# Inverse-transform tail of the Fourier MLP kernel: four-channel chunks, a three-slot ring for the split sums, and alternating PSUM banks for the final products

A Trainium2 kernel in raw Bass, reviewed for correctness before it was run.

## The reference

~~~python
import numpy as np
import jax
import jax.numpy as jnp
def _softmax(x, axis=-1):
    return jax.nn.softmax(x, axis=axis)
def _gelu(x):
    return jax.nn.gelu(x, approximate=True)
def _silu(x):
    return jax.nn.silu(x)
def _sigmoid(x):
    return jax.nn.sigmoid(x)
def _layernorm(x, axis=-1, eps=1e-5):
    m = jnp.mean(x, axis=axis, keepdims=True)
    v = jnp.var(x, axis=axis, keepdims=True)
    return (x - m) / jnp.sqrt(v + eps)
def _scatter_add(tgt, idx, src, axis=0):
    return tgt.at[idx].add(src)
def _segment_sum(src, seg, n):
    return jax.ops.segment_sum(src, seg, n)
kernel_name = 'mk_conv_seq_d1_conv_nhwc768_1b4fcf'
def setup_inputs(seed: int = 0):
    np.random.seed(seed)
    _w = jnp.asarray
    def _rec_inputs():
        import jax
        import jax.numpy as jnp
        _gk = jax.random.key(seed)
        x = -4.65e-05 + 0.9999 * jax.random.normal(jax.random.fold_in(_gk, 1), (4, 128, 128, 768), jnp.float32)
        return x
    x = _rec_inputs()
    def _L0_conv_setup():
        import jax, jax.numpy as jnp
        import numpy as np
        HIDDEN = 768
        NUM_BLOCKS = 8
        BLOCK = HIDDEN // NUM_BLOCKS
        FACTOR = 1
        LAMBDA = 0.01
        SCALE = 0.02
        def _softshrink(v, lam):
            return jnp.sign(v) * jnp.maximum(jnp.abs(v) - lam, 0.0)
        key = jax.random.key(seed)
        k0, k1, k2, k3, k4 = jax.random.split(key, 5)
        B, H, W, C = (4, 128, 128, HIDDEN)
        x = jax.random.normal(k0, (B, H, W, C), dtype=jnp.float32)
        w1 = SCALE * jax.random.normal(k1, (2, NUM_BLOCKS, BLOCK, BLOCK * FACTOR), dtype=jnp.float32)
        b1 = SCALE * jax.random.normal(k2, (2, NUM_BLOCKS, BLOCK * FACTOR), dtype=jnp.float32)
        w2 = SCALE * jax.random.normal(k3, (2, NUM_BLOCKS, BLOCK * FACTOR, BLOCK), dtype=jnp.float32)
        b2 = SCALE * jax.random.normal(k4, (2, NUM_BLOCKS, BLOCK), dtype=jnp.float32)
        return {'x': x, 'w1': w1, 'b1': b1, 'w2': w2, 'b2': b2}
    _L0_conv_all = _L0_conv_setup()
    _L0_conv_in = {k: v for k, v in _L0_conv_all.items() if k in ('w1', 'b1', 'w2', 'b2', )}
    del _L0_conv_all
    return {
        "x": x,
        "L0_conv_w1": _L0_conv_in["w1"],
        "L0_conv_b1": _L0_conv_in["b1"],
        "L0_conv_w2": _L0_conv_in["w2"],
        "L0_conv_b2": _L0_conv_in["b2"],
    }
def reference(x, L0_conv_w1, L0_conv_b1, L0_conv_w2, L0_conv_b2):
    import jax
    import jax.numpy as jnp
    def _L0_conv_ref(x, w1, b1, w2, b2):
        import jax, jax.numpy as jnp
        import numpy as np
        HIDDEN = 768
        NUM_BLOCKS = 8
        BLOCK = HIDDEN // NUM_BLOCKS
        FACTOR = 1
        LAMBDA = 0.01
        SCALE = 0.02
        def _softshrink(v, lam):
            return jnp.sign(v) * jnp.maximum(jnp.abs(v) - lam, 0.0)
        bias = x
        dtype = x.dtype
        B, H, W, C = x.shape
        xf = jnp.fft.rfft2(x.astype(jnp.float32), axes=(1, 2), norm='ortho')
        xf = xf.reshape(B, H, W // 2 + 1, NUM_BLOCKS, BLOCK)
        xr, xi = (xf.real, xf.imag)
        o1r = jax.nn.relu(jnp.einsum('bhwni,nio->bhwno', xr, w1[0]) - jnp.einsum('bhwni,nio->bhwno', xi, w1[1]) + b1[0])
        o1i = jax.nn.relu(jnp.einsum('bhwni,nio->bhwno', xi, w1[0]) + jnp.einsum('bhwni,nio->bhwno', xr, w1[1]) + b1[1])
        o2r = jnp.einsum('bhwni,nio->bhwno', o1r, w2[0]) - jnp.einsum('bhwni,nio->bhwno', o1i, w2[1]) + b2[0]
        o2i = jnp.einsum('bhwni,nio->bhwno', o1i, w2[0]) + jnp.einsum('bhwni,nio->bhwno', o1r, w2[1]) + b2[1]
        o = jnp.stack([o2r, o2i], axis=-1)
        o = _softshrink(o, LAMBDA)
        xc = jax.lax.complex(o[..., 0], o[..., 1]).reshape(B, H, W // 2 + 1, C)
        out = jnp.fft.irfft2(xc, s=(H, W), axes=(1, 2), norm='ortho')
        return out.astype(dtype) + bias
    def _gn(v, G=32, eps=1e-5):
        B_, H_, W_, C_ = v.shape
        g = v.reshape(B_, H_, W_, G, C_ // G)
        m = jnp.mean(g, axis=(1, 2, 4), keepdims=True)
        s = jnp.var(g, axis=(1, 2, 4), keepdims=True)
        return ((g - m) / jnp.sqrt(s + eps)).reshape(v.shape)
    def _ln_c(v, eps=1e-6):
        m = jnp.mean(v, axis=-1, keepdims=True)
        s = jnp.var(v, axis=-1, keepdims=True)
        return (v - m) / jnp.sqrt(s + eps)
    def _ln_t(v, eps=1e-5):
        m = jnp.mean(v, axis=-1, keepdims=True)
        s = jnp.var(v, axis=-1, keepdims=True)
        return (v - m) / jnp.sqrt(s + eps)
    def _to_tokens(v):
        B_, H_, W_, C_ = v.shape
        return v.reshape(B_, H_ * W_, C_)
    def _from_tokens(t, like):
        return t.reshape(like.shape)
    x = _L0_conv_ref(x, L0_conv_w1, L0_conv_b1, L0_conv_w2, L0_conv_b2)
    return x
_drawn_inputs = setup_inputs
def setup_inputs(seed=0):
    import zlib
    import numpy as np
    out = dict(_drawn_inputs(seed))
    spreads = {}
    factors = {'L0_conv_b1': 8.0}
    for name, (base, spread) in spreads.items():
        noise = np.random.default_rng([zlib.crc32(name.encode()), seed]).standard_normal(out[name].shape)
        drawn = base * np.exp(spread * noise) if base else spread * noise
        out[name] = jnp.asarray(drawn.astype(out[name].dtype))
    for name, factor in factors.items():
        out[name] = (out[name] * factor).astype(out[name].dtype)
    return out
~~~

## The kernel before

This version passed the check below.

~~~python
from contextlib import ExitStack
import numpy as np
import concourse.bass as bass
from concourse import mybir
F32 = mybir.dt.float32
F32R = mybir.dt.float32r
ALU = mybir.AluOpType
ACT = mybir.ActivationFunctionType
IMAGES, SIZE, HIDDEN, BLOCKS = 4, 128, 768, 8
BLOCK = HIDDEN // BLOCKS
UNITS = IMAGES * BLOCKS
HALF = SIZE // 2
LAMBDA = 0.01
FW_EVEN, FW_ODD, FH, IH, FLIP_RE, FLIP_IM, IW_COS, IW_SIN = (slice(SIZE * i, SIZE * (i + 1)) for i in range(8))
STEPS = [(0, HALF)] + [(k, k + 1) for k in range(1, HALF - 1, 2)] + [(HALF - 1,)]
NS = len(STEPS)
FLIP_AT = 6
A_SLOTS = 4
NA = SIZE // A_SLOTS
E_CHANNELS = 4
NE = BLOCK // E_CHANNELS
CHUNK = 12
NQ = BLOCK // CHUNK
EQ = CHUNK // E_CHANNELS
F_SLOTS = [(0, HALF // 2 + 1), (HALF // 2 + 1, HALF + 1), (HALF + 1, SIZE - HALF // 2 + 1), (SIZE - HALF // 2 + 1, SIZE)]
FQ = len(F_SLOTS)
NF = NQ * FQ
PIECES = [(1, 16), (17, 32), (33, 48), (49, HALF - 1)]
ROWS = [[(0, 17), (112, 128)], [(17, 33), (96, 112)], [(33, 49), (80, 96)], [(49, 80)]]
NP = len(PIECES)
FOLD_ROWS = 8
NFOLD = 2 * NP
NROWS = sum(map(len, ROWS))
A_ORDER = [g for i in range(NA // 2) for g in (i, NA - 1 - i)]
SEGMENTS = [(0, 0, BLOCK, 0, 0), (0, BLOCK, SIZE, 1, 0), (1, 0, HALF, 1, SIZE - BLOCK), (1, HALF, SIZE, 0, 0),
            (2, 0, BLOCK - HALF, 0, HALF), (2, BLOCK - HALF, SIZE, 1, 0)]
W2_COLUMNS = [0, 0, 2 * BLOCK, 4 * BLOCK, 6 * BLOCK, 6 * BLOCK]
NEGATED = [(BLOCK, SIZE, 0), (0, HALF, 2 * BLOCK), (BLOCK - HALF, HALF, 6 * BLOCK), (HALF, SIZE, 6 * BLOCK)]
def constants():
    k = np.arange(SIZE)
    cos = np.cos(2 * np.pi * np.outer(k, k) / SIZE)
    sin = np.sin(2 * np.pi * np.outer(k, k) / SIZE)
    kw = np.arange(1, HALF)
    even = np.zeros((SIZE, SIZE))
    even[:, 0], even[:, 1] = cos[:, 0], cos[:, HALF]
    even[:, 2::2], even[:, 3::2] = cos[:, kw], -sin[:, kw]
    odd = np.zeros((SIZE, SIZE))
    odd[:, 0:-2:2], odd[:, 1:-2:2] = sin[:, kw], cos[:, kw]
    odd[:, -2], odd[:, -1] = cos[:, 0], cos[:, HALF]
    fh = np.concatenate([cos[:HALF + 1], sin[HALF + 1:]])
    fh[[0, HALF]] /= 2
    ih = np.concatenate([cos[:, :HALF + 1], -sin[:, HALF + 1:]], axis=1)
    iw_cos, iw_sin = np.zeros((SIZE, SIZE)), np.zeros((SIZE, SIZE))
    iw_cos[0], iw_cos[1] = cos[0], cos[HALF]
    iw_sin[0], iw_sin[1] = -cos[0], -cos[HALF]
    iw_cos[2::2], iw_cos[3::2] = 2 * cos[kw], -2 * sin[kw]
    iw_sin[2::2], iw_sin[3::2] = -2 * sin[kw], -2 * cos[kw]
    flip = np.eye(SIZE)[(-k) % SIZE]
    scale = 1.0 / SIZE
    parts = [even * scale, odd * scale, fh, ih, (np.eye(SIZE) + flip) / 2, (np.eye(SIZE) - flip) / 2,
             iw_cos * scale, iw_sin * scale]
    return np.concatenate(parts, axis=1).astype(np.float32)
def fourier_mlp(nc, x, w1, b1, w2, b2, dft, out):
    with ExitStack() as ctx:
        def sb(name, shape, dtype=F32):
            return ctx.enter_context(nc.sbuf_tensor(name, shape, dtype))
        def sem(name):
            return ctx.enter_context(nc.semaphore(name))
        xs = [sb(f"x{i}", [SIZE, SIZE, BLOCK]) for i in range(2)]
        spectrum = sb("spectrum", [SIZE, (SIZE + 2) * SIZE])
        U = spectrum[:, :].rearrange("p (j s) -> p j s", s=SIZE)
        mixed = [sb(f"mixed{i}", [SIZE, 2, 2 * BLOCK]) for i in range(2)]
        hidden = [sb(f"hidden{i}", [SIZE, 3, SIZE]) for i in range(2)]
        biased = [sb(f"biased{i}", [SIZE, 4, BLOCK]) for i in range(2)]
        clipped = [sb(f"clipped{i}", [SIZE, 4, BLOCK]) for i in range(2)]
        real_kw = sb("real_kw", [SIZE, 4, BLOCK])
        sums_high, sums_low = (sb(f"sums_{x}", [SIZE, SIZE, CHUNK], F32R) for x in ("high", "low"))
        doubled = sb("doubled", [SIZE, FOLD_ROWS, BLOCK])
        mats = sb("mats", [SIZE, 6 * SIZE])
        iw_high, iw_low = (sb(f"iw_{x}", [SIZE, 2, SIZE], F32R) for x in ("high", "low"))
        w1t = [sb(f"w1t{i}", [BLOCK, 3 * BLOCK]) for i in range(2)]
        w2t = [sb(f"w2t{i}", [SIZE, 8 * BLOCK]) for i in range(2)]
        b1t = [sb(f"b1t{i}", [SIZE, 3]) for i in range(2)]
        b2t = [sb(f"b2t{i}", [SIZE, 4, BLOCK]) for i in range(2)]
        psum = ctx.enter_context(nc.psum_tensor("psum", [SIZE, 8, 512], F32))
        def bank(i, p=SIZE, n=512):
            return psum[0:p, i, 0:n]
        def bank_a(g):
            return bank(4 + g % 4, BLOCK)
        def bank_b(s):
            return bank(s % 2, SIZE, 4 * BLOCK).rearrange("p (k y) -> p k y", k=2)
        def bank_c(s):
            return bank(2 + s % 2, SIZE, 3 * SIZE).rearrange("p (t y) -> p t y", t=3)
        def bank_d(s):
            return bank(4 + s % 2, SIZE, 4 * BLOCK)
        bank_flip = bank(6, SIZE, 2 * BLOCK).rearrange("p (k c) -> p k c", k=2)
        def bank_e(e):
            return bank(4 + e % 4).rearrange("p (c h) -> p h c", h=SIZE)
        def bank_f(j):
            lo, hi = F_SLOTS[j]
            return bank(j, SIZE, (hi - lo) * CHUNK).rearrange("p (h c) -> p h c", c=CHUNK)
        x_loaded = [[sem(f"x_loaded{i}_{p}") for p in range(NP)] for i in range(2)]
        x_folded = [sem(f"x_folded{i}") for i in range(2)]
        x_stored = [sem(f"x_stored{i}") for i in range(2)]
        w_loaded = [sem(f"w_loaded{i}") for i in range(2)]
        W_LOADS = 1 + 3 * len(SEGMENTS) + 2
        mats_loaded, iw_loaded = sem("mats_loaded"), sem("iw_loaded")
        iw_split = sem("iw_split")
        padding_set = sem("padding_set")
        w_negated = sem("w_negated")
        u_zeroed = sem("u_zeroed")
        a_done, a_copied = sem("a_done"), sem("a_copied")
        b_done, b_copied = sem("b_done"), sem("b_copied")
        c_done, relu_done = sem("c_done"), sem("relu_done")
        d_done, bias_added, clip_done, shrunk = sem("d_done"), sem("bias_added"), sem("clip_done"), sem("shrunk")
        flip_done, flip_copied = sem("flip_done"), sem("flip_copied")
        e_done, high_copied, low_copied = sem("e_done"), sem("high_copied"), sem("low_copied")
        f_done, f_added = sem("f_done"), sem("f_added")
        pool_steps, dve_sums = sem("pool_steps"), sem("dve_sums")
        unfold_even, unfolded = sem("unfold_even"), sem("unfolded")
        block = ctx.enter_context(nc.Block())
        PAIRS = UNITS // 2
        PER_IMAGE = BLOCKS // 2
        def channels(m, par):
            return bass.ds((m % PER_IMAGE) * (2 * BLOCK) + par * BLOCK, BLOCK)
        def pixels(t, m, par):
            return t[m // PER_IMAGE].rearrange("h w c -> w h c")[:, :, channels(m, par)]
        def mirrored(t, lo, hi):
            return t[:, SIZE - hi:SIZE - lo + 1, :][:, ::-1, :]
        def tiles(s):
            return 3 if len(STEPS[s]) == 2 else 2
        @block.sync
        def _(sp):
            def load_x(m, par):
                src = pixels(x, m, par)
                for p, rows in enumerate(ROWS):
                    for lo, hi in rows:
                        sp.dma_start(xs[par][:, lo:hi, :], src[:, lo:hi, :]).then_inc(x_loaded[par][p], 16)
            def load_w(m, par):
                blk = (m % PER_IMAGE) * 2 + par
                def put(dst, src):
                    sp.dma_start(dst, src).then_inc(w_loaded[par], 16)
                put(w1t[par][:, BLOCK:].rearrange("p (r o) -> p r o", r=2), w1[:, blk].rearrange("r i o -> i r o"))
                for (tile, lo, hi, r, c), col in zip(SEGMENTS, W2_COLUMNS):
                    rows = slice(c, c + hi - lo)
                    for half in range(2):
                        put(w2t[par][lo:hi, col + half * BLOCK:col + (half + 1) * BLOCK], w2[half ^ r, blk, rows])
                    with nc.allow_non_contiguous_dma(reason="a bias on each partition"):
                        put(b1t[par][lo:hi, tile:tile + 1], b1[r, blk, rows].unsqueeze(1))
                for k in range(2):
                    put(b2t[par][:, 2 * k:2 * k + 2], b2[:, blk].partition_broadcast(SIZE))
            def store(m, par):
                dst = pixels(out, m, par)
                for i, rows in enumerate(ROWS):
                    sp.wait_ge(unfolded, (m * 2 + par) * NP + (i + 1))
                    for lo, hi in rows:
                        sp.dma_start(dst[:, lo:hi, :], xs[par][:, lo:hi, :]).then_inc(x_stored[par], 16)
            sp.dma_start(mats[:, :], dft[:, 0:6 * SIZE]).then_inc(mats_loaded, 16)
            sp.dma_start(biased[0][:, :, :].rearrange("p a b -> p (a b)")[:, 0:2 * SIZE],
                         dft[:, 6 * SIZE:]).then_inc(iw_loaded, 16)
            load_x(0, 0)
            load_w(0, 0)
            load_x(0, 1)
            load_w(0, 1)
            with sp.Fori(0, PAIRS - 1) as m:
                for par in range(2):
                    store(m, par)
                    sp.wait_ge(x_stored[par], (m + 1) * (16 * NROWS))
                    load_x(m + 1, par)
                    load_w(m + 1, par)
            for par in range(2):
                store(PAIRS - 1, par)
            for par in range(2):
                sp.wait_ge(x_stored[par], PAIRS * 16 * NROWS)
        @block.gpsimd
        def _(pool):
            def fold(m, par):
                t = xs[par]
                steps = (m * 2 + par - 1) * (2 * NFOLD)
                for i in range(NFOLD):
                    lo, hi = i * FOLD_ROWS + 1, min((i + 1) * FOLD_ROWS, HALF - 1)
                    if i % 2 == 0:
                        pool.wait_ge(x_loaded[par][i // 2], (m + 1) * (16 * len(ROWS[i // 2])))
                    up, down, twice = t[:, lo:hi + 1, :], mirrored(t, lo, hi), doubled[:, 0:hi + 1 - lo]
                    if i > 0:
                        pool.wait_ge(x_folded[par], m * NFOLD + i)
                    pool.tensor_tensor(twice, down, down, ALU.add).then_inc(pool_steps, 1)
                    pool.tensor_tensor(up, up, down, ALU.add).then_inc(pool_steps, 1)
                    ends = t[:, 0:1] if i == 0 else t[:, HALF:HALF + 1]
                    if i in (0, NFOLD - 1):
                        pool.tensor_tensor(ends, ends, ends, ALU.add)
                    pool.wait_ge(pool_steps, steps + 2 * (i + 1))
                    pool.tensor_tensor(down, up, twice, ALU.subtract).then_inc(x_folded[par], 1)
            fold(0, 1)
            with pool.Fori(1, PAIRS) as m:
                for par in range(2):
                    pool.wait_ge(x_folded[1 - par], (m + par) * NFOLD)
                    fold(m, par)
        @block.scalar
        def _(act):
            with act.Fori(0, PAIRS) as m:
                for par in range(2):
                    n = m * 2 + par
                    for i, g in enumerate(A_ORDER):
                        act.wait_ge(a_done, n * NA + (i + 1))
                        src = bank_a(i).rearrange("p (s j) -> p j s", s=A_SLOTS)
                        lo = g * A_SLOTS
                        if lo < HALF:
                            last = act.activation(U[0:BLOCK, 0:SIZE, lo:lo + A_SLOTS], src, ACT.Copy)
                        elif lo == HALF:
                            act.activation(U[0:BLOCK, 0:SIZE, lo:lo + 1], src[:, :, 0:1], ACT.Copy)
                            last = act.activation(U[0:BLOCK, 2:SIZE + 2, lo + 1:lo + A_SLOTS], src[:, :, 1:], ACT.Copy)
                        else:
                            last = act.activation(U[0:BLOCK, 2:SIZE + 2, lo:lo + A_SLOTS], src, ACT.Copy)
                        last.then_inc(a_copied, 1)
                    act.wait_ge(w_loaded[par], (m + 1) * W_LOADS * 16)
                    for s in range(NS + 1):
                        if s < NS:
                            k = len(STEPS[s])
                            act.wait_ge(b_done, n * NS + (s + 1))
                            act.activation(mixed[s % 2][:, 0:k], bank_b(s)[:, 0:k], ACT.Copy).then_inc(b_copied, 1)
                        if s > 0:
                            t = s - 1
                            act.wait_ge(c_done, n * NS + (t + 1))
                            for tile in range(tiles(t)):
                                last = act.activation(hidden[t % 2][:, tile], bank_c(t)[:, tile], ACT.Relu,
                                                      bias=b1t[par][:, tile:tile + 1])
                            last.then_inc(relu_done, 1)
                        if s == FLIP_AT + 1:
                            act.wait_ge(flip_done, n + 1)
                            act.activation(U[:, 0:2, 0:BLOCK], bank_flip, ACT.Copy).then_inc(flip_copied, 1)
                    for e in range(NE):
                        if e % EQ == 0 and e > 0:
                            act.wait_ge(f_done, n * NF + (e // EQ) * FQ)
                        act.wait_ge(e_done, n * NE + (e + 1))
                        c = (e % EQ) * E_CHANNELS
                        act.activation(sums_high[:, :, c:c + E_CHANNELS], bank_e(e), ACT.Copy).then_inc(high_copied, 1)
        @block.vector
        def _(dve):
            for t in w2t:
                dve.memset(t[HALF:SIZE, 2 * BLOCK:4 * BLOCK], 0.0).then_inc(padding_set, 1)
                dve.memset(t[0:HALF, 4 * BLOCK:6 * BLOCK], 0.0).then_inc(padding_set, 1)
            iw = biased[0][:, :, :].rearrange("p a b -> p (a b)")[:, 0:2 * SIZE].rearrange("p (a b) -> p a b", a=2)
            dve.wait_ge(iw_loaded, 16)
            dve.tensor_copy(iw_high[:, :, :], iw).then_inc(iw_split, 1)
            dve.wait_ge(iw_split, 1)
            dve.tensor_tensor(iw_low[:, :, :], iw, iw_high[:, :, :], ALU.subtract).then_inc(iw_split, 1)
            t = xs[0]
            for i, (lo, hi) in enumerate(PIECES):
                up, down = t[:, lo:hi + 1, :], mirrored(t, lo, hi)
                dve.wait_ge(x_loaded[0][i], 16 * len(ROWS[i]))
                dve.tensor_tensor(up, up, down, ALU.add).then_inc(dve_sums, 1)
                ends = t[:, 0:1] if i == 0 else t[:, HALF:HALF + 1]
                if i in (0, NP - 1):
                    dve.tensor_tensor(ends, ends, ends, ALU.add)
                dve.wait_ge(dve_sums, i + 1)
                dve.scalar_tensor_tensor(down, down, -2.0, up, op0=ALU.mult, op1=ALU.add).then_inc(x_folded[0], 2)
            with dve.Fori(0, PAIRS) as m:
                for par in range(2):
                    n = m * 2 + par
                    t = xs[par]
                    dve.memset(U[0:BLOCK, SIZE:SIZE + 2, 0:HALF + 1], 0.0).then_inc(u_zeroed, 1)
                    dve.memset(U[0:BLOCK, 0:2, HALF + 1:SIZE], 0.0).then_inc(u_zeroed, 1)
                    dve.wait_ge(w_loaded[par], (m + 1) * W_LOADS * 16)
                    w1_im = slice(0, BLOCK)
                    dve.tensor_scalar(w1t[par][:, w1_im], w1t[par][:, 2 * BLOCK:], -1.0, None,
                                      ALU.mult).then_inc(w_negated, 1)
                    for lo, hi, col in NEGATED:
                        part = w2t[par][lo:hi, col:col + BLOCK]
                        dve.tensor_scalar(part, part, -1.0, None, ALU.mult).then_inc(w_negated, 1)
                    for s, kws in enumerate(STEPS):
                        rows = 2 * len(kws)
                        v, c = biased[s % 2][:, 0:rows], clipped[s % 2][:, 0:rows]
                        dve.wait_ge(d_done, n * NS + (s + 1))
                        dve.tensor_tensor(v, bank_d(s).rearrange("p (k c) -> p k c", c=BLOCK)[:, 0:rows],
                                          b2t[par][:, 0:rows], ALU.add).then_inc(bias_added, 1)
                        dve.wait_ge(bias_added, n * NS + (s + 1))
                        dve.tensor_scalar(c, v, LAMBDA, -LAMBDA, ALU.min, ALU.max).then_inc(clip_done, 1)
                        dve.wait_ge(clip_done, n * NS + (s + 1))
                        dst = real_kw[:, :, :] if s == 0 else U[:, 2 * kws[0]:2 * kws[0] + rows, 0:BLOCK]
                        dve.tensor_tensor(dst, v, c, ALU.subtract).then_inc(shrunk, 1)
                    for q in range(NQ + 1):
                        if q < NQ:
                            for e in range(q * EQ, (q + 1) * EQ):
                                dve.wait_ge(high_copied, n * NE + (e + 1))
                                c = (e % EQ) * E_CHANNELS
                                part = slice(c, c + E_CHANNELS)
                                dve.tensor_tensor(sums_low[:, :, part], bank_e(e), sums_high[:, :, part],
                                                  ALU.subtract).then_inc(low_copied, 1)
                        if q > 0:
                            c = (q - 1) * CHUNK
                            for j, (lo, hi) in enumerate(F_SLOTS):
                                dve.wait_ge(f_done, n * NF + ((q - 1) * FQ + j + 1))
                                part = t[:, lo:hi, c:c + CHUNK]
                                dve.scalar_tensor_tensor(part, part, 0.5, bank_f(j), op0=ALU.mult,
                                                         op1=ALU.add).then_inc(f_added, 1)
                    dve.wait_ge(f_added, n * NF + NF)
                    for lo, hi in PIECES:
                        dve.tensor_tensor(t[:, lo:hi + 1, :], t[:, lo:hi + 1, :], mirrored(t, lo, hi),
                                          ALU.add).then_inc(unfold_even, 1)
                    for i, (lo, hi) in enumerate(PIECES):
                        dve.wait_ge(unfold_even, n * NP + (i + 1))
                        dve.scalar_tensor_tensor(mirrored(t, lo, hi), mirrored(t, lo, hi), -2.0, t[:, lo:hi + 1, :],
                                                 op0=ALU.mult, op1=ALU.add).then_inc(unfolded, 1)
        @block.tensor
        def _(pe):
            def mat(columns):
                return mats[:, columns]
            def stage_a(m, par, n):
                for at, g in enumerate(A_ORDER):
                    if at % (NA // NP) == 0:
                        pe.wait_ge(x_folded[par], m * NFOLD + 2 * (at // (NA // NP) + 1))
                    if at >= 4:
                        pe.wait_ge(a_copied, n * NA + (at - 3))
                    for i in range(A_SLOTS):
                        slot = g * A_SLOTS + i
                        last = pe.matmul(bank_a(at)[:, i * SIZE:(i + 1) * SIZE], xs[par][:, slot, :],
                                         mat(FW_EVEN if slot <= HALF else FW_ODD), start=True, stop=True)
                    last.then_inc(a_done, 1)
            def stage_b(par, n, s):
                if s == 0:
                    pe.wait_ge(w_negated, (n + 1) * (1 + len(NEGATED)))
                    pe.wait_ge(u_zeroed, n * 2 + 2)
                    pe.wait_ge(a_copied, n * NA + NA)
                    pe.wait_ge(f_added, n * NF)
                if s >= 2:
                    pe.wait_ge(b_copied, n * NS + (s - 1))
                for k, kw in enumerate(STEPS[s]):
                    re, im = (kw // HALF, SIZE + kw // HALF) if kw % HALF == 0 else (2 * kw, 2 * kw + 1)
                    pe.matmul(bank_b(s)[:, k], U[0:BLOCK, re], w1t[par][:, BLOCK:], start=True, stop=False)
                    last = pe.matmul(bank_b(s)[:, k], U[0:BLOCK, im], w1t[par][:, :2 * BLOCK], start=False, stop=True)
                last.then_inc(b_done, 1)
            def stage_c(n, s):
                pe.wait_ge(b_copied, n * NS + (s + 1))
                if s >= 2:
                    pe.wait_ge(relu_done, n * NS + (s - 1))
                flat = mixed[s % 2][:, :, :].rearrange("p k y -> p (k y)")
                for tile in range(tiles(s)):
                    last = pe.matmul(bank_c(s)[:, tile], flat[:, tile * SIZE:(tile + 1) * SIZE], mat(FH),
                                     start=True, stop=True)
                last.then_inc(c_done, 1)
            def stage_d(par, n, s):
                pe.wait_ge(relu_done, n * NS + (s + 1))
                if s >= 2:
                    pe.wait_ge(bias_added, n * NS + (s - 1))
                one, both = 2 * BLOCK, len(STEPS[s]) * 2 * BLOCK
                h, w, sums_d = hidden[s % 2], w2t[par], bank_d(s)
                pe.matmul(sums_d[:, 0:both], h[:, 1], w[:, one:one + both], start=True, stop=False)
                last = pe.matmul(sums_d[:, 0:one], h[:, 0], w[:, 0:one], start=False, stop=both == one)
                if both > one:
                    last = pe.matmul(sums_d[:, one:both], h[:, 2], w[:, 3 * one:], start=False, stop=True)
                last.then_inc(d_done, 1)
            def flip(n):
                pe.wait_ge(shrunk, n * NS + 1)
                pe.matmul(bank_flip, mat(FLIP_RE), real_kw[:, 0::2], start=True, stop=False)
                pe.matmul(bank_flip, mat(FLIP_IM), real_kw[:, 1::2], start=False, stop=True).then_inc(flip_done, 1)
            def stage_e(n, q):
                if q == 0:
                    pe.wait_ge(shrunk, n * NS + NS)
                    pe.wait_ge(flip_copied, n + 1)
                for e in range(q * EQ, (q + 1) * EQ):
                    if e >= 4:
                        pe.wait_ge(low_copied, n * NE + (e - 3))
                    for i in range(E_CHANNELS):
                        c = e * E_CHANNELS + i
                        last = pe.matmul(bank_e(e)[:, :, i], U[:, 0:SIZE, c], mat(IH),
                                         start=True, stop=True)
                    last.then_inc(e_done, 1)
            def stage_f(n, q):
                pe.wait_ge(low_copied, n * NE + (q + 1) * EQ)
                for j, (lo, hi) in enumerate(F_SLOTS):
                    if q > 0:
                        pe.wait_ge(f_added, n * NF + ((q - 1) * FQ + j + 1))
                    kind = j // 2
                    high, low = sums_high[:, lo:hi, :], sums_low[:, lo:hi, :]
                    pe.matmul(bank_f(j), iw_high[:, kind], high, start=True, stop=False)
                    pe.matmul(bank_f(j), iw_high[:, kind], low, start=False, stop=False)
                    pe.matmul(bank_f(j), iw_low[:, kind], high, start=False, stop=True).then_inc(f_done, 1)
            pe.wait_ge(iw_split, 2)
            pe.wait_ge(mats_loaded, 16)
            pe.wait_ge(padding_set, 2 * len(w2t))
            with pe.Fori(0, PAIRS) as m:
                for par in range(2):
                    n = m * 2 + par
                    stage_a(m, par, n)
                    for s in range(NS + 2):
                        if s < NS:
                            stage_b(par, n, s)
                        if 1 <= s <= NS:
                            stage_c(n, s - 1)
                        if s >= 2:
                            stage_d(par, n, s - 2)
                        if s == FLIP_AT:
                            flip(n)
                    for q in range(NQ + 1):
                        if q < NQ:
                            stage_e(n, q)
                        if q > 0:
                            stage_f(n, q - 1)
INPUTS = ["x", "L0_conv_w1", "L0_conv_b1", "L0_conv_w2", "L0_conv_b2"]
def kernel(**inputs):
    import concourse.bacc as bacc
    from concourse.bass_utils import run_bass_kernel_spmd
    nc = bacc.Bacc("TRN2", target_bir_lowering=False, num_devices=1)
    arrays = {name: np.ascontiguousarray(inputs[name]) for name in INPUTS}
    arrays["dft"] = constants()
    args = [nc.dram_tensor(name, a.shape, F32, kind="ExternalInput").ap() for name, a in arrays.items()]
    out = nc.dram_tensor("out", arrays["x"].shape, F32, kind="ExternalOutput").ap()
    fourier_mlp(nc, *args, out)
    result = run_bass_kernel_spmd(nc, [arrays], core_ids=[0])
    return result.results[0]["out"]
~~~

## The change

The inverse-height transform (stage E) and inverse-width transform (stage F) used to exchange twelve-channel chunks through a single pair of SBUF buffers, so ScalarE had to wait for each chunk's products before refilling. The chunk is now four channels, one PSUM bank of stage E output. `sums_high` and `sums_low` become rings of three slots, and stage F trails stage E by two chunks. Stage F writes two banks per chunk and alternates between banks 0-1 and 2-3, so TensorE, ScalarE and VectorE can work on different chunks at once.

~~~diff
--- before.py
+++ after.py
@@ -16,14 +16,13 @@
 NS = len(STEPS)
 FLIP_AT = 6
 A_SLOTS = 4
 NA = SIZE // A_SLOTS
-E_CHANNELS = 4
-NE = BLOCK // E_CHANNELS
-CHUNK = 12
+CHUNK = 4
 NQ = BLOCK // CHUNK
-EQ = CHUNK // E_CHANNELS
-F_SLOTS = [(0, HALF // 2 + 1), (HALF // 2 + 1, HALF + 1), (HALF + 1, SIZE - HALF // 2 + 1), (SIZE - HALF // 2 + 1, SIZE)]
+RING = 3
+LAG = RING - 1
+F_SLOTS = [(0, HALF + 1), (HALF + 1, SIZE)]
 FQ = len(F_SLOTS)
 NF = NQ * FQ
 PIECES = [(1, 16), (17, 32), (33, 48), (49, HALF - 1)]
 ROWS = [[(0, 17), (112, 128)], [(17, 33), (96, 112)], [(33, 49), (80, 96)], [(49, 80)]]
@@ -73,9 +72,9 @@
         hidden = [sb(f"hidden{i}", [SIZE, 3, SIZE]) for i in range(2)]
         biased = [sb(f"biased{i}", [SIZE, 4, BLOCK]) for i in range(2)]
         clipped = [sb(f"clipped{i}", [SIZE, 4, BLOCK]) for i in range(2)]
         real_kw = sb("real_kw", [SIZE, 4, BLOCK])
-        sums_high, sums_low = (sb(f"sums_{x}", [SIZE, SIZE, CHUNK], F32R) for x in ("high", "low"))
+        sums_high, sums_low = (sb(f"sums_{x}", [SIZE, RING, SIZE, CHUNK], F32R) for x in ("high", "low"))
         doubled = sb("doubled", [SIZE, FOLD_ROWS, BLOCK])
         mats = sb("mats", [SIZE, 6 * SIZE])
         iw_high, iw_low = (sb(f"iw_{x}", [SIZE, 2, SIZE], F32R) for x in ("high", "low"))
         w1t = [sb(f"w1t{i}", [BLOCK, 3 * BLOCK]) for i in range(2)]
@@ -93,13 +92,13 @@
             return bank(2 + s % 2, SIZE, 3 * SIZE).rearrange("p (t y) -> p t y", t=3)
         def bank_d(s):
             return bank(4 + s % 2, SIZE, 4 * BLOCK)
         bank_flip = bank(6, SIZE, 2 * BLOCK).rearrange("p (k c) -> p k c", k=2)
-        def bank_e(e):
-            return bank(4 + e % 4).rearrange("p (c h) -> p h c", h=SIZE)
-        def bank_f(j):
+        def bank_e(q):
+            return bank(4 + q % 4).rearrange("p (c h) -> p h c", h=SIZE)
+        def bank_f(q, j):
             lo, hi = F_SLOTS[j]
-            return bank(j, SIZE, (hi - lo) * CHUNK).rearrange("p (h c) -> p h c", c=CHUNK)
+            return bank(FQ * (q % 2) + j, SIZE, (hi - lo) * CHUNK).rearrange("p (h c) -> p h c", c=CHUNK)
         x_loaded = [[sem(f"x_loaded{i}_{p}") for p in range(NP)] for i in range(2)]
         x_folded = [sem(f"x_folded{i}") for i in range(2)]
         x_stored = [sem(f"x_stored{i}") for i in range(2)]
         w_loaded = [sem(f"w_loaded{i}") for i in range(2)]
@@ -228,14 +227,11 @@
                             last.then_inc(relu_done, 1)
                         if s == FLIP_AT + 1:
                             act.wait_ge(flip_done, n + 1)
                             act.activation(U[:, 0:2, 0:BLOCK], bank_flip, ACT.Copy).then_inc(flip_copied, 1)
-                    for e in range(NE):
-                        if e % EQ == 0 and e > 0:
-                            act.wait_ge(f_done, n * NF + (e // EQ) * FQ)
-                        act.wait_ge(e_done, n * NE + (e + 1))
-                        c = (e % EQ) * E_CHANNELS
-                        act.activation(sums_high[:, :, c:c + E_CHANNELS], bank_e(e), ACT.Copy).then_inc(high_copied, 1)
+                    for q in range(NQ):
+                        act.wait_ge(e_done, n * NQ + (q + 1))
+                        act.activation(sums_high[:, q % RING], bank_e(q), ACT.Copy).then_inc(high_copied, 1)
         @block.vector
         def _(dve):
             for t in w2t:
                 dve.memset(t[HALF:SIZE, 2 * BLOCK:4 * BLOCK], 0.0).then_inc(padding_set, 1)
@@ -278,22 +274,19 @@
                         dve.tensor_scalar(c, v, LAMBDA, -LAMBDA, ALU.min, ALU.max).then_inc(clip_done, 1)
                         dve.wait_ge(clip_done, n * NS + (s + 1))
                         dst = real_kw[:, :, :] if s == 0 else U[:, 2 * kws[0]:2 * kws[0] + rows, 0:BLOCK]
                         dve.tensor_tensor(dst, v, c, ALU.subtract).then_inc(shrunk, 1)
-                    for q in range(NQ + 1):
+                    for q in range(NQ + LAG):
                         if q < NQ:
-                            for e in range(q * EQ, (q + 1) * EQ):
-                                dve.wait_ge(high_copied, n * NE + (e + 1))
-                                c = (e % EQ) * E_CHANNELS
-                                part = slice(c, c + E_CHANNELS)
-                                dve.tensor_tensor(sums_low[:, :, part], bank_e(e), sums_high[:, :, part],
-                                                  ALU.subtract).then_inc(low_copied, 1)
-                        if q > 0:
-                            c = (q - 1) * CHUNK
+                            dve.wait_ge(high_copied, n * NQ + (q + 1))
+                            dve.tensor_tensor(sums_low[:, q % RING], bank_e(q), sums_high[:, q % RING],
+                                              ALU.subtract).then_inc(low_copied, 1)
+                        if q >= LAG:
+                            c = (q - LAG) * CHUNK
                             for j, (lo, hi) in enumerate(F_SLOTS):
-                                dve.wait_ge(f_done, n * NF + ((q - 1) * FQ + j + 1))
+                                dve.wait_ge(f_done, n * NF + ((q - LAG) * FQ + (j + 1)))
                                 part = t[:, lo:hi, c:c + CHUNK]
-                                dve.scalar_tensor_tensor(part, part, 0.5, bank_f(j), op0=ALU.mult,
+                                dve.scalar_tensor_tensor(part, part, 0.5, bank_f(q - LAG, j), op0=ALU.mult,
                                                          op1=ALU.add).then_inc(f_added, 1)
                     dve.wait_ge(f_added, n * NF + NF)
                     for lo, hi in PIECES:
                         dve.tensor_tensor(t[:, lo:hi + 1, :], t[:, lo:hi + 1, :], mirrored(t, lo, hi),
@@ -357,26 +350,22 @@
             def stage_e(n, q):
                 if q == 0:
                     pe.wait_ge(shrunk, n * NS + NS)
                     pe.wait_ge(flip_copied, n + 1)
-                for e in range(q * EQ, (q + 1) * EQ):
-                    if e >= 4:
-                        pe.wait_ge(low_copied, n * NE + (e - 3))
-                    for i in range(E_CHANNELS):
-                        c = e * E_CHANNELS + i
-                        last = pe.matmul(bank_e(e)[:, :, i], U[:, 0:SIZE, c], mat(IH),
-                                         start=True, stop=True)
-                    last.then_inc(e_done, 1)
+                if q >= 4:
+                    pe.wait_ge(low_copied, n * NQ + (q - 3))
+                for i in range(CHUNK):
+                    last = pe.matmul(bank_e(q)[:, :, i], U[:, 0:SIZE, q * CHUNK + i], mat(IH), start=True, stop=True)
+                last.then_inc(e_done, 1)
             def stage_f(n, q):
-                pe.wait_ge(low_copied, n * NE + (q + 1) * EQ)
+                pe.wait_ge(low_copied, n * NQ + (q + 1))
                 for j, (lo, hi) in enumerate(F_SLOTS):
-                    if q > 0:
-                        pe.wait_ge(f_added, n * NF + ((q - 1) * FQ + j + 1))
-                    kind = j // 2
-                    high, low = sums_high[:, lo:hi, :], sums_low[:, lo:hi, :]
-                    pe.matmul(bank_f(j), iw_high[:, kind], high, start=True, stop=False)
-                    pe.matmul(bank_f(j), iw_high[:, kind], low, start=False, stop=False)
-                    pe.matmul(bank_f(j), iw_low[:, kind], high, start=False, stop=True).then_inc(f_done, 1)
+                    if q >= 2:
+                        pe.wait_ge(f_added, n * NF + ((q - 2) * FQ + (j + 1)))
+                    high, low = sums_high[:, q % RING, lo:hi], sums_low[:, q % RING, lo:hi]
+                    pe.matmul(bank_f(q, j), iw_high[:, j], high, start=True, stop=False)
+                    pe.matmul(bank_f(q, j), iw_high[:, j], low, start=False, stop=False)
+                    pe.matmul(bank_f(q, j), iw_low[:, j], high, start=False, stop=True).then_inc(f_done, 1)
             pe.wait_ge(iw_split, 2)
             pe.wait_ge(mats_loaded, 16)
             pe.wait_ge(padding_set, 2 * len(w2t))
             with pe.Fori(0, PAIRS) as m:
@@ -391,13 +380,13 @@
                         if s >= 2:
                             stage_d(par, n, s - 2)
                         if s == FLIP_AT:
                             flip(n)
-                    for q in range(NQ + 1):
+                    for q in range(NQ + LAG):
                         if q < NQ:
                             stage_e(n, q)
-                        if q > 0:
-                            stage_f(n, q - 1)
+                        if q >= LAG:
+                            stage_f(n, q - LAG)
 INPUTS = ["x", "L0_conv_w1", "L0_conv_b1", "L0_conv_w2", "L0_conv_b2"]
 def kernel(**inputs):
     import concourse.bacc as bacc
     from concourse.bass_utils import run_bass_kernel_spmd
~~~

## The check

The check is the build for the chip, then a run in the instruction-level simulator with its race detector on. The run must end, and the outputs must be finite and agree with the reference within bounds. The ways it can end:

A. it passes
B. a data race: two accesses to the same memory (SBUF, PSUM or DRAM) that nothing orders, a PSUM bank conflict among them
C. a semaphore race: a wait that different increments can meet, or an increment or clear that is not ordered with a wait and can change what the wait sees
D. deadlock or hang: instructions wait on each other for ever, whether the build finds the cycle, the simulator stops, or the run times out
E. NaN or inf turns up in an output or on the way
F. wrong values: finite, but they differ from the reference by more than the check allows
G. a read of memory that was never written or still holds another tile's data, or an access out of bounds
H. the build refuses the kernel: no space, an operand or instruction that the hardware rules do not allow, or a check of the builder such as low-precision accumulation
I. the chip stops the program with an error

## The review, before the run

**Ring slots of `sums_high` and `sums_low`.** This place deserves the least trust, because the explicit `act.wait_ge(f_done, ...)` is gone. ScalarE refills slot `q % RING` after only `act.wait_ge(e_done, n * NQ + (q + 1))`. The previous reader of that slot is `stage_f(n, q - 3)`.

TensorE runs `stage_e(n, q)` and then `stage_f(n, q - LAG)` with `LAG = 2`: e0, e1, e2 f0, e3 f1, e4 f2. So f(q-3) is issued in trip q-1, just before e(q). The Trainium skill's TensorE page says matmuls start and complete in program order, so the `e_done` increment of e(q) follows every read of f(q-3). For q=3, e3 comes after f0.

The passing version already relies on this pattern. `hidden[t % 2]` is rewritten after `c_done`, and its reader d(t-2) is ordered only by standing earlier on TensorE. The race detector accepted that.

- VectorE's write of `sums_low[:, q % RING]` waits `high_copied` q+1, which follows e(q) and therefore f(q-3). Safe.
- VectorE's read of `sums_high` in low(q) must precede ScalarE's refill q+3. f(q) waits `low_copied` q+1 and precedes e(q+3). Safe.
- Across units, slot 0 was last used at q=21. All of `stage_f(n, 21..23)` precede the next unit's e0. Safe.

**Stage E banks, `4 + q % 4`.** e(q) overwrites the bank of q-4. The wait `low_copied >= n*NQ + (q - 3)` means low(q-4) has finished, and low(q-4) itself waited for ScalarE's copy. At q<4, the `shrunk`, `flip_copied` and earlier `a_copied` waits cover the users of banks 4 to 7. The next unit's stage A reuses banks 4-7 without a wait for `at < 4`, but f(23) has already waited for all 24 `low_copied`.

**Stage F banks, `FQ * (q % 2) + j`.** These are banks 0-3. f(q, j) overwrites the bank of (q-2, j), and `f_added >= n*NF + ((q - 2) * FQ + (j + 1))` names exactly that read. For q<2 the earlier users are stages B and C, closed because every stage D waited `relu_done`. The next unit's stage B waits `f_added >= n * NF`. `f_done` and `f_added` are counted and waited for bank by bank, so no bank is shared unordered.

**Counts.** NQ=24, FQ=2, NF=48. Per unit there are 24 increments each of `e_done`, `high_copied` and `low_copied`, and 48 each of `f_done` and `f_added`. VectorE's last trip, q=25, waits `f_done` n*48+48. The unfold waits `n * NF + NF`. `f_done` peaks at 1536, below the 5376 that `w_loaded` already reaches. Each of these semaphores is incremented by one engine in order, so no wait can be met by the wrong increment.

**Deadlock.** In trip q TensorE needs low(q-4), low(q-2) and f_added(q-4). VectorE produces these in trips q-4 and q-2, where it needs at most f_done(q-4), issued in TensorE trip q-2. ScalarE waits only on `e_done`. There is no cycle.

**Shapes and space.** `bank_e` is [128,128,4], 512 floats, which fills one bank. `bank_f` is 65*4=260 or 63*4=252 floats, within a bank. `sums_high[:, q % RING, lo:hi]` is a contiguous [128,65,4] or [128,63,4]. Each ring takes 3*128*4*4 = 6144 bytes per partition, as the old buffer did. No use of `NE`, `EQ` or `E_CHANNELS` remains.

**Values.** The old `kind = j // 2` mapped rows 0-64 to 0 and 65-127 to 1; the new slots make `j` that index. Channel `q * CHUNK + i` covers 0-95, and VectorE's `c = (q - LAG) * CHUNK` matches. The three split products keep the same operands and `start`/`stop` flags, each group in its own bank. Every slot is written before stage F reads it.

**`U` and `xs`.** The next memset and stage A copies of `U` follow the last `f_done` and `a_done`, both after e(23). The `xs` updates are disjoint by channel or, within a chunk, by the rows of `F_SLOTS`, and `f_added` gates the unfold.

A 93%, B 3%, C 0.5%, D 1%, E 0.3%, F 1%, G 0.4%, H 0.7%, I 0.1%.

Forecast: A

## The result

The version passed the check.

## Why

**Slots of the two rings.** ScalarE writes `sums_high[:, q % RING]` after only `act.wait_ge(e_done, n * NQ + (q + 1))`; the old wait on `f_done` is gone. TensorE's program order replaces it. Each trip issues `stage_e(n, q)` and then `stage_f(n, q - LAG)`, so f(q-3) runs in trip q-1, ahead of e(q). The trips read e0, e1, e2 f0, e3 f1. The increment of e3 therefore stands behind f0's reads of slot 0.

The Trainium skill's TensorE page says matmuls start and complete in program order. The earlier passing version leans on the same order: `hidden[t % 2]` is refilled after `c_done`, while d(t-2) is ordered only by standing earlier on TensorE.

VectorE needs `sums_high` until low(q) is finished. f(q) waits `low_copied` to n * NQ + (q + 1) and precedes e(q+3), so the refill waits for that read too. `sums_low` is refilled after `high_copied`, which follows e(q) and thus f(q-3).

Without the `f_done` wait, this issue order needs at least LAG + 1 slots. With two slots and the same lag, f(q-2) would stand behind e(q), and ScalarE could overwrite its input: a race (not run).

**Stage E banks, 4 + q % 4.** `pe.wait_ge(low_copied, n * NQ + (q - 3))` asks for low(0) to low(q-4), the last reader of the bank. The wait is already implied: f(q-3), which stands ahead of e(q) on TensorE, waits `low_copied` to n * NQ + (q - 2). In the first four trips, `shrunk`, `flip_copied` and the earlier `a_copied` wait close the older readers.

**Stage F banks, FQ * (q % 2) + j.** Chunks q and q-2 share a pair. `pe.wait_ge(f_added, n * NF + ((q - 2) * FQ + (j + 1)))` counts exactly the VectorE read of (q-2, j). A wait one chunk older would open a race (not run). Across units, stage B waits `f_added` to n * NF, which, as before the change, includes banks 2 and 3 before stage C reaches them.

**Progress.** f(q-2) in trip q needs low(q-2) and f_added of chunk q-4. VectorE supplies both in its own trip q-2, where it needs ScalarE's copy of e(q-2) and the products f(q-4). TensorE issued e(q-2) and f(q-4) in its trip q-2. ScalarE waits on `e_done` alone in this loop.

**Values.** 24 chunks of four cover channels 0 to 95, once each. `F_SLOTS` has two slots, rows 0-64 and 65-127, so `j` takes the part of the old `j // 2` when it picks `iw_high[:, j]`. A bank holds at most 65 * 4 = 260 floats for stage F and 512 for stage E.

The pass agrees with all of this but isolates no single wait. It does not show which waits are strictly needed, and no timing is shown.

## On a chip

The code guards each reused PSUM bank with a semaphore before another engine touches it, as the Trainium skill's PSUM page asks, and TensorE's completion order comes from the skill's TensorE page. No run on a chip is shown, so the real rounding of the F32R split products and any speed gain stay open.

## The review in hindsight

The forecast was right. The deciding step was to take the removed `f_done` wait as the main suspect and look for what stood in its place: "f(q-3) is issued in trip q-1, just before e(q)". It listed the first trips, then supported the argument with `hidden[t % 2]`, which the earlier passing version orders in the same way.

It also closed the less obvious half of the ring: VectorE's read of `sums_high` against ScalarE's refill three chunks later, through the `low_copied` wait in f(q). The bank arguments named the exact chunk behind each count, both inside a unit and at its ends. The checks of counts, capacity and the `kind` index agree with the code.

## What to carry to other kernels

When a change removes a buffer-free wait from a software pipeline, look for a later instruction of the reader's engine that the writer still waits on, and check that the last read is issued ahead of it. The argument rests on TensorE's in-order completion of matmuls; here, with the leading stage issued first in each trip, it also needs a ring of at least one slot more than the lag. Check a second reader on another engine separately, and recount each PSUM wait as the exact chunk that last used the bank, unit boundaries included.
